# A change to a kernel

A Trainium2 kernel in Tile for eight cores. Each change is traced through the code before it is run; then its result is given, and at the end why.

## The inputs

From the reference program:

~~~python
kernel_name = 'mk_vit_tower_cls_d1_tok_img1024_r4_82cc04'
~~~

The reference program's inputs, by name, type and shape, before any split over the cores:

~~~text
x: bfloat16 [8, 1, 512, 256]
cls_tok: bfloat16 [1, 1, 256]
L0_tok_w_qkv: bfloat16 [768, 256]
L0_tok_b_qkv: bfloat16 [768]
L0_tok_w_out: bfloat16 [256, 256]
L0_tok_b_out: bfloat16 [256]
L0_attn_a_params: bfloat16 [128]
L0_attn_B_w: bfloat16 [256, 256]
L0_attn_C_w: bfloat16 [256, 256]
L0_attn_D: bfloat16 [256]
L0_ffn_Wg_s: bfloat16 [512, 256]
L0_ffn_Wu_s: bfloat16 [512, 256]
L0_ffn_Wd_s: bfloat16 [256, 512]
L0_ffn_Wg: bfloat16 [8, 512, 256]
L0_ffn_Wu: bfloat16 [8, 512, 256]
L0_ffn_Wd: bfloat16 [8, 256, 512]
L0_ffn_Wr: bfloat16 [8, 256]
L0_ffn_rb: bfloat16 [8]
~~~

## The kernel

This version passes the check below.

~~~python
import math
import numpy as np
import ml_dtypes
import concourse.bass as bass
import concourse.tile as tile
from concourse import mybir
BF = mybir.dt.bfloat16
F32 = mybir.dt.float32
I32 = mybir.dt.int32
AF = mybir.ActivationFunctionType
ALU = mybir.AluOpType
AX = mybir.AxisListType
GROUPS = [list(range(8))]
SAFE_NORM2 = 288.0
SPARSE_FROM = 1
def input_shard_spec():
    return {"x": (("core_a", "core_b", "hbm"), None, None, None)}
def _split_bf16(a, parts):
    out, r = [], np.asarray(a, np.float64)
    for _ in range(parts):
        p = r.astype(np.float32).astype(ml_dtypes.bfloat16)
        out.append(p)
        r = r - p.astype(np.float64)
    return out
def _constants():
    f = np.arange(128)
    n = np.arange(256)
    ang = 2 * np.pi * np.outer(n, f) / 256
    fwd = np.concatenate([np.cos(ang), -np.sin(ang)], axis=1)
    fwd[:, 128] = (-1.0) ** n
    inv = 2.0 * np.concatenate([np.cos(ang), -np.sin(ang)], axis=1) / 256
    inv[:, 0] = 1.0 / 256
    inv[:, 128] = (-1.0) ** n / 256
    sn = -2.0 * np.sin(2 * np.pi * np.outer(np.arange(1, 129), f) / 256)
    sn[127] = 0.0
    sn[:, 0] = 0.0
    p, m = np.arange(128)[:, None], np.arange(32)[None, :]
    sel = [((m == 4 * i + p // 32) & (p % 32 < 16)) for i in range(8)]
    cols = [np.eye(128).astype(ml_dtypes.bfloat16)]
    cols += _split_bf16(sn, 3)
    cols += [np.concatenate(sel, axis=1).astype(ml_dtypes.bfloat16)]
    cols += [np.tile(np.arange(1, 129), (128, 1)).astype(ml_dtypes.bfloat16)]
    for m in (fwd, inv):
        for part in _split_bf16(m, 2):
            cols += [part[:128], part[128:]]
    return np.ascontiguousarray(np.concatenate(cols, axis=1))
def kernel(tc: tile.TileContext, ins: dict, outs: list) -> None:
    nc = tc.nc
    out = outs[0]
    consts_np = _constants()
    cdram = nc.inline_tensor(consts_np, name="consts")
    with tc.sbuf_pool(name="w", bufs=1) as wp, tc.sbuf_pool(name="work", bufs=2) as sp, \
            tc.psum_pool(name="big", bufs=5) as pbig, tc.psum_pool(name="half", bufs=1) as phalf:
        halves = phalf.tile([128, 2, 256], F32, name="halves")
        ybank = phalf.tile([128, 512], F32, name="ybank")
        pvbank = phalf.tile([128, 512], F32, name="pvbank")
        free = [0, 1]
        def misc():
            i = free.pop(0)
            return i, halves[:, i, :]
        def acquire():
            while not free:
                yield now[0] + 0.1
            return misc()
        def big():
            return pbig.tile([128, 512], F32, name="big", tag="big")
        zeros = wp.tile([128, 512], BF, name="zeros")
        nc.vector.memset(zeros[:], 0.0)
        dummy = wp.tile([128, 1], F32, name="dummy")
        nc.scalar.activation(dummy[:], zeros[:, 0:1], AF.Exp)
        bpad = wp.tile([1, 2, 16, 32], BF, name="bpad")
        nc.gpsimd.memset(bpad[:], 0.0)
        nc.gpsimd.memset(bpad[:, 1, :, 16:17], 1.0)
        wqp = wp.tile([128, 2, 16, 32], BF, name="wqp")
        wkp = wp.tile([128, 2, 16, 32], BF, name="wkp")
        nc.vector.memset(wqp[:], 0.0)
        nc.vector.memset(wkp[:], 0.0)
        ones = wp.tile([128, 128], BF, name="ones")
        nc.vector.memset(ones[:], 1.0)
        mhalf = wp.tile([128, 1], F32, name="mhalf")
        nc.vector.memset(mhalf[:], -0.5)
        V = wp.tile([128, 4, 16, 17], BF, name="V")
        nc.vector.memset(V[:], 1.0)
        QZ = wp.tile([128, 4, 4, 4, 128], BF, name="QZ")
        head = wp.tile([128, 4], F32, name="head")
        nc.gpsimd.memset(head[:], 0.0)
        for j in range(4):
            nc.gpsimd.memset(head[32 * j:32 * (j + 1), j:j + 1], 1.0)
        warm = big()
        for i in range(10):
            nc.tensor.matmul(warm[:], zeros[:, 0:128], zeros[:], start=True, stop=True)
        xT = wp.tile([128, 2, 512], BF, name="xT")
        wq = wp.tile([128, 2, 768], BF, name="wq")
        nc.sync.dma_start_transpose(xT[:], ins["x"][0, 0])
        nc.sync.dma_start_transpose(wq[:], ins["L0_tok_w_qkv"][:, :])
        brow = wp.tile([1, 768], BF, name="brow")
        nc.scalar.dma_start(out=brow[:], in_=ins["L0_tok_b_qkv"][:].unsqueeze(0))
        cst = wp.tile([128, consts_np.shape[1]], BF, name="cst")
        nc.sync.dma_start(out=cst[:, 0:896], in_=cdram[:, 0:896])
        pcol = wp.tile([128, 1], BF, name="pcol")
        nc.scalar.dma_start(out=pcol[:], in_=ins["L0_attn_a_params"][:].unsqueeze(1))
        borow = wp.tile([1, 256], BF, name="borow")
        nc.scalar.dma_start(out=borow[:], in_=ins["L0_tok_b_out"][:].unsqueeze(0))
        rbrow = wp.tile([1, 8], BF, name="rbrow")
        nc.scalar.dma_start(out=rbrow[:], in_=ins["L0_ffn_rb"][:].unsqueeze(0))
        clsrow = wp.tile([1, 256], BF, name="clsrow")
        nc.scalar.dma_start(out=clsrow[:], in_=ins["cls_tok"][0])
        wr = wp.tile([8, 256], BF, name="wr")
        nc.scalar.dma_start(out=wr[:], in_=ins["L0_ffn_Wr"][:, :])
        dcol = wp.tile([128, 2], BF, name="dcol")
        with nc.allow_non_contiguous_dma(reason="256 elements"):
            nc.gpsimd.dma_start(out=dcol[:], in_=ins["L0_attn_D"][:].rearrange("(k p) -> p k", p=128))
        bw = wp.tile([128, 2, 256], BF, name="bw")
        nc.sync.dma_start(out=bw[:], in_=ins["L0_attn_B_w"][:, :].rearrange("(k p) d -> p k d", p=128))
        nc.sync.dma_start(out=cst[:, 896:], in_=cdram[:, 896:])
        woT = wp.tile([128, 2, 256], BF, name="woT")
        nc.sync.dma_start_transpose(woT[:], ins["L0_tok_w_out"][:, :])
        cT = wp.tile([128, 2, 256], BF, name="cT")
        nc.sync.dma_start_transpose(cT[:], ins["L0_attn_C_w"][:, :])
        WG = wp.tile([128, 9, 2, 512], BF, name="WG")
        WU = wp.tile([128, 9, 2, 512], BF, name="WU")
        WD = wp.tile([128, 9, 4, 256], BF, name="WD")
        for e in range(9):
            nc.sync.dma_start_transpose(WG[:, e], ins["L0_ffn_Wg_s"][:, :] if e == 0 else ins["L0_ffn_Wg"][e - 1])
            nc.sync.dma_start_transpose(WU[:, e], ins["L0_ffn_Wu_s"][:, :] if e == 0 else ins["L0_ffn_Wu"][e - 1])
            nc.sync.dma_start_transpose(WD[:, e], ins["L0_ffn_Wd_s"][:, :] if e == 0 else ins["L0_ffn_Wd"][e - 1])
        wg, wu, wd = ([w[:, e] for e in range(9)] for w in (WG, WU, WD))
        ident = cst[:, 0:128]
        number = cst[:, 768:776]
        sn = [cst[:, 128 * (1 + i):128 * (2 + i)] for i in range(3)]
        sel = [cst[:, 512 + 32 * i:512 + 32 * (i + 1)] for i in range(8)]
        fwd = [[cst[:, 896 + 512 * s + 256 * k:896 + 512 * s + 256 * (k + 1)] for k in range(2)] for s in range(2)]
        inv = [[cst[:, 1920 + 512 * s + 256 * k:1920 + 512 * s + 256 * (k + 1)] for k in range(2)] for s in range(2)]
        bv4 = brow[:].rearrange("p (h c) -> p h c", c=48)
        nc.gpsimd.tensor_copy(bpad[:, 0, :, 0:16], bv4[:, :, 0:16])
        nc.gpsimd.tensor_copy(bpad[:, 1, :, 0:16], bv4[:, :, 16:32])
        bvp = wp.tile([1, 256], BF, name="bvp")
        nc.gpsimd.tensor_copy(bvp[:].rearrange("p (h c) -> p h c", c=16), bv4[:, :, 32:48])
        wqv = wq[:].rearrange("p k (h c) -> p k h c", c=48)
        nc.vector.tensor_copy(wqp[:, :, :, 0:16], wqv[:, :, :, 0:16])
        nc.vector.tensor_copy(wkp[:, :, :, 0:16], wqv[:, :, :, 16:32])
        one1 = ones[0:1, 0:1]
        hf, ps = misc()
        bp2 = bpad[:].rearrange("p a (g j) c -> p (a g) (j c)", j=4)
        for i in range(8):
            nc.tensor.matmul(ps[:, i:i + 1], bp2[:, i, :], one1, start=True, stop=True)
        for k in range(2):
            nc.tensor.matmul(ps[:, 8 + k:9 + k], bvp[:, 128 * k:128 * (k + 1)], one1, start=True, stop=True)
        bcol = wp.tile([128, 10], F32, name="bcol")
        nc.vector.tensor_copy(bcol[:], ps[:, 0:10])
        bvb = wp.tile([128, 2], BF, name="bvb")
        nc.vector.tensor_copy(bvb[:], ps[:, 8:10])
        free.append(hf)
        QK = wp.tile([128, 2, 4, 512], BF, name="QK")
        def qk(g):
            for a, w in ((0, wqp), (1, wkp)):
                ps = big()
                for k in range(2):
                    nc.tensor.matmul(ps[:], w[:, k, 4 * g:4 * g + 4, :].rearrange("p h c -> p (h c)"),
                                     xT[:, k, :], start=k == 0, stop=k == 1)
                if a == 0:
                    nc.scalar.activation(QK[:, 0, g, :], ps[:], AF.Identity, bias=bcol[:, g:g + 1])
                else:
                    nc.vector.tensor_scalar(QK[:, 1, g, :], ps[:], bcol[:, 4 + g:5 + g], None, op0=ALU.add)
            for j in range(4):
                nc.vector.tensor_scalar(QZ[:, 0, g, j, :], QK[:, 0, g, 0:128], head[:, j:j + 1], None, op0=ALU.mult)
        def values(t2):
            vp = big()
            for t in range(2):
                tt = 2 * t2 + t
                for k in range(2):
                    nc.tensor.matmul(vp[:, 256 * t:256 * (t + 1)], xT[:, k, 128 * tt:128 * (tt + 1)],
                                     wqv[:, k, :, 32:48], start=k == 0, stop=k == 1)
            nc.vector.tensor_copy(V[:, 2 * t2:2 * t2 + 2, :, 0:16],
                                  vp[:].rearrange("p (t h c) -> p t h c", t=2, c=16))
        Vg = V[:].rearrange("p k (g j) c -> p k g j c", j=4)
        pvg = pvbank[:, 0:272].rearrange("p (g j c) -> p g j c", j=4, c=17)
        def weights_tile():
            return sp.tile([128, 4, 4, 128], BF, name="pt", tag="pt", bufs=4)
        def at(v, dim, i):
            key = [slice(None)] * len(v.shape)
            key[dim] = i if isinstance(i, int) else bass.ds(i, 1)
            v = v[tuple(key)]
            if not isinstance(i, int):
                names = [f"d{n}" for n in range(len(v.shape))]
                out_names = names[:dim - 1] + [f"({names[dim - 1]} {names[dim]})"] + names[dim + 1:]
                v = v.rearrange(" ".join(names) + " -> " + " ".join(out_names))
            return v
        def scores(c, g, jj, pt, qks):
            st = [big(), big()]
            for kc in range(4):
                for j2 in range(2):
                    r = 32 * (2 * jj + j2)
                    nc.tensor.matmul(st[j2][:, 128 * kc:128 * (kc + 1)], qks[r:r + 17, 1, 128 * kc:128 * (kc + 1)],
                                     qks[r:r + 17, 0, 128 * c:128 * (c + 1)], start=True, stop=True)
            for j2 in range(2):
                nc.scalar.activation(pt[:, 2 * jj + j2].rearrange("p b q -> p (b q)"), st[j2][:], AF.Exp, scale=0.25)
        def scores4(c, g, kc, pt):
            st = big()
            nc.tensor.matmul(st[:], QK[:, 1, g, 128 * kc:128 * (kc + 1)], QZ[:, c, g].rearrange("p j q -> p (j q)"), start=True, stop=True)
            nc.scalar.activation(pt[:, :, kc, :], st[:].rearrange("p (j q) -> p j q", j=4), AF.Exp, scale=0.25)
        def weigh(g, js, pt):
            for j in js:
                for kc in range(4):
                    nc.tensor.matmul(at(pvg[:, :, j, :], 1, g), pt[:, j, kc, :], at(Vg[:, kc, :, j, :], 1, g),
                                     start=kc == 0, stop=kc == 3)
        nps = ybank
        def norms(g):
            sq = sp.tile([128, 2, 512], BF, name="sq", tag="sq", bufs=2)
            nc.vector.tensor_tensor(sq[:], QK[:, :, g, :], QK[:, :, g, :], op=ALU.mult)
            for a in range(2):
                nc.tensor.matmul(nps[0:32, :], sel[2 * g + a], sq[:, a, :], start=g == 0 and a == 0, stop=g == 3 and a == 1)
        HT = wp.tile([128, 2, 256], BF, name="HT")
        lam = wp.tile([128, 16], F32, name="lam")
        tab = wp.tile([128, 2, 514], F32, name="tab")
        tmp = wp.tile([128, 2, 2, 256], F32, name="tmp")
        def s0(hp):
            if hp % 2 == 0:
                pt0.append(weights_tile())
            for kc in (0, 1):
                scores4(0, hp // 2, 2 * (hp % 2) + kc, pt0[hp // 2])
        def w0(hp):
            weigh(hp // 2, (2 * (hp % 2), 2 * (hp % 2) + 1), pt0[hp // 2])
        pt0 = []
        def spread(c, eng):
            for j in range(4):
                eng.tensor_scalar(QZ[:, c, :, j, :], QK[:, 0, :, 128 * c:128 * (c + 1)], head[:, j:j + 1], 0.0, op0=ALU.mult, op1=ALU.add)
        qk(0)
        hf, ps = misc()
        for s in range(3):
            nc.tensor.matmul(ps[:, 0:1], sn[s], pcol[:], start=s == 0, stop=s == 2)
        om, w2, den, rec, num = (lam[:, i:i + 1] for i in range(5))
        nc.vector.tensor_copy(om, ps[:, 0:1])
        free.append(hf)
        nc.vector.tensor_tensor(w2, om, om, op=ALU.mult)
        nc.vector.tensor_scalar(den, w2, 1.0, None, op0=ALU.add)
        nc.vector.reciprocal(rec, den)
        qk(1)
        s0(0)
        s0(1)
        clsf = wp.tile([1, 256], F32, name="clsf")
        nc.vector.tensor_copy(clsf[:], clsrow[:])
        mv0 = wp.tile([1, 10], F32, name="mv0")
        nc.vector.bn_stats(mv0[:, 4:10], clsf[:])
        nc.vector.bn_aggr(mv0[:, 0:2], mv0[:, 4:10])
        nc.vector.tensor_scalar(mv0[:, 2:3], mv0[:, 1:2], 1e-5, None, op0=ALU.add)
        nc.gpsimd.tensor_tensor(mv0[:, 3:4], mv0[:, 2:3], mhalf[0:1], op=ALU.pow)
        u0 = wp.tile([1, 256], BF, name="u0")
        qk(2)
        nc.vector.tensor_scalar(u0[:], clsf[:], mv0[:, 0:1], mv0[:, 3:4], op0=ALU.subtract, op1=ALU.mult)
        s0(2)
        values(0)
        s0(3)
        qk(3)
        norms(0)
        values(1)
        s0(4)
        norms(1)
        w0(0)
        s0(5)
        w0(1)
        norms(2)
        s0(6)
        norms(3)
        nmax = wp.tile([128, 2], F32, name="nmax")
        nc.vector.tensor_reduce(nmax[0:32, 0:1], nps[0:32, :], axis=AX.X, op=ALU.max)
        bad = wp.tile([128, 1], BF, name="bad")
        nc.vector.tensor_scalar(bad[0:32], nmax[0:32, 0:1], SAFE_NORM2, -1.0, op0=ALU.is_le, op1=ALU.mult)
        w0(2)
        w0(3)
        hf, fps = misc()
        nc.tensor.matmul(fps[0:1, 0:1], bad[0:32], ones[0:32, 0:1], start=True, stop=True)
        flag = wp.tile([1, 1], I32, name="flag")
        nc.vector.tensor_scalar(flag[:], fps[0:1, 0:1], 32.0, None, op0=ALU.add)
        free.append(hf)
        s0(7)
        spread(1, nc.vector)
        w0(4)
        w0(5)
        P = nc.gpsimd
        P.tensor_scalar(num, w2, -1.0, 1.0, op0=ALU.mult, op1=ALU.add)
        P.tensor_tensor(tab[:, 0, 1:2], num, rec, op=ALU.mult)
        P.tensor_tensor(num, om, rec, op=ALU.mult)
        P.tensor_scalar(tab[:, 1, 1:2], num, -2.0, 0.0, op0=ALU.mult, op1=ALU.add)
        P.memset(tab[:, 0, 0:1], 1.0)
        P.memset(tab[:, 1, 0:1], 0.0)
        def power(b):
            n = 1 << b
            for a in range(2):
                P.tensor_scalar(tmp[:, a, :, 0:n], tab[:, :, 1:n + 1], tab[:, a, n:n + 1], 0.0, op0=ALU.mult, op1=ALU.add)
            P.tensor_tensor(tab[:, 0, n + 1:2 * n + 1], tmp[:, 0, 0, 0:n], tmp[:, 1, 1, 0:n], op=ALU.subtract)
            P.tensor_tensor(tab[:, 1, n + 1:2 * n + 1], tmp[:, 0, 1, 0:n], tmp[:, 1, 0, 0:n], op=ALU.add)
        for b in range(7):
            power(b)
        gtp = big()
        for dk in range(2):
            for k in range(2):
                for s in range(2):
                    nc.tensor.matmul(gtp[:, 256 * dk:256 * (dk + 1)], bw[:, k, 128 * dk:128 * (dk + 1)], fwd[s][k],
                                     start=k == 0 and s == 0, stop=k == 1 and s == 1)
        GT = wp.tile([128, 2, 256], BF, name="GT")
        nc.vector.tensor_copy(GT[:].rearrange("p k f -> p (k f)"), gtp[:])
        pt1 = []
        def s1(g):
            if len(pt1) <= g:
                pt1.append(weights_tile())
            for kc in range(4):
                scores4(1, g, kc, pt1[g])
        s1(0)
        w0(6)
        w0(7)
        s1(1)
        unsafe = nc.values_load(flag[0:1, 0:1], min_val=0, max_val=32)
        with tc.If(unsafe > 0):
            mw = sp.tile([128, 4, 4, 4, 32], BF, name="mw", tag="xs", bufs=1)
            nc.vector.memset(mw[:], 0.0)
            with tc.For_i(0, 4, 1) as g:
                qkg = sp.tile([128, 2, 512], BF, name="qkg", bufs=1)
                nc.vector.tensor_copy(qkg[:], at(QK[:], 2, g))
                for c in range(4):
                    mx = sp.tile([128, 4], F32, name="mx")
                    for j in range(4):
                        st = big()
                        nc.tensor.matmul(st[:], qkg[32 * j:32 * j + 16, 0, 128 * c:128 * (c + 1)],
                                         qkg[32 * j:32 * j + 16, 1, :], start=True, stop=True)
                        nc.vector.tensor_reduce(mx[:, j:j + 1], st[:], axis=AX.X, op=ALU.max)
                    nc.vector.tensor_scalar(at(mw[:, c, :, :, 16], 1, g), mx[:], -1.0, None, op0=ALU.mult)
            for g in range(4):
                mp = big()
                for c in range(4):
                    nc.tensor.matmul(mp[:, 128 * c:128 * (c + 1)], mw[:, c, g].rearrange("p j c -> p (j c)"), ident,
                                     start=True, stop=True)
                nc.vector.tensor_tensor(QK[:, 0, g, :], QK[:, 0, g, :], mp[:], op=ALU.add)
            with tc.For_i(0, 4, 1) as g:
                qkg = sp.tile([128, 2, 512], BF, name="qkg", bufs=1)
                nc.vector.tensor_copy(qkg[:], at(QK[:], 2, g))
                pt = weights_tile()
                for jj in range(2):
                    scores(0, g, jj, pt, qkg)
                    weigh(g, (2 * jj, 2 * jj + 1), pt)
            spread(1, nc.vector)
            s1(0)
            s1(1)
        power(7)
        power(8)
        wrT = wp.tile([128, 2, 8], BF, name="wrT")
        biasb = wp.tile([128, 256], F32, name="biasb")
        ddiag = wp.tile([128, 2, 128], BF, name="ddiag")
        dcf = wp.tile([128, 2], F32, name="dcf")
        now = [31.0]
        T = {"pe": 31.0, "act": 31.0, "dve": 31.0, "pool": 31.0}
        slots = [31.0] * 5
        rate = [1950.0]
        def op(eng, cost, after=0.0):
            T[eng] = max(T[eng], after, now[0]) + cost
            return T[eng] + 0.2
        def pe(cols, n=1, after=0.0):
            return op("pe", max(cols / rate[0], 0.028 * n), after)
        def slot():
            slots.sort()
            return slots.pop(0)
        def prep():
            hf, ps = yield from acquire()
            for k in range(2):
                nc.tensor.matmul(ps[:], bvb[:, k:k + 1].to_broadcast([128, 128]), woT[:, k, :], start=k == 0, stop=False)
            nc.tensor.matmul(ps[:], ones[0:1, :], borow[:], start=False, stop=True)
            yield pe(768)
            nc.vector.tensor_copy(biasb[:], ps[:])
            free.append(hf)
            op("dve", 0.35)
            yield now[0] + 0.5
            htp = big()
            t = slot()
            for fk in range(2):
                for k in range(2):
                    for s in range(2):
                        nc.tensor.matmul(htp[:, 256 * fk:256 * (fk + 1)], inv[s][k][:, 128 * fk:128 * (fk + 1)], cT[:, k, :],
                                         start=k == 0 and s == 0, stop=k == 1 and s == 1)
            yield pe(2048, after=t)
            nc.vector.tensor_copy(HT[:].rearrange("p k f -> p (k f)"), htp[:])
            slots.append(op("dve", 0.6))
            yield now[0] + 0.5
            hf, ps = yield from acquire()
            ps = ps.bitcast(BF)
            for k in range(2):
                nc.tensor.transpose(ps[:, 8 * k:8 * k + 8], wr[:, 128 * k:128 * (k + 1)], ident[0:8, 0:8])
            yield pe(16, 2)
            nc.vector.tensor_copy(wrT[:].rearrange("p k e -> p (k e)"), ps[:, 0:16])
            free.append(hf)
            nc.vector.tensor_copy(dcf[:], dcol[:])
            for k in range(2):
                nc.vector.tensor_scalar(ddiag[:, k, :], ident, dcf[:, k:k + 1], None, op0=ALU.mult)
            op("dve", 0.4)
            prepared[0] = True
        prepared = [False]
        def layernorm(src, n, tag):
            st = sp.tile([128, 6], F32, name="bnst", tag="bnst" + tag)
            mv = sp.tile([128, 4], F32, name="mv", tag="mv" + tag)
            nc.vector.bn_stats(st[0:n], src)
            nc.vector.bn_aggr(mv[0:n, 0:2], st[0:n])
            nc.vector.tensor_scalar(mv[0:n, 2:3], mv[0:n, 1:2], 1e-5, None, op0=ALU.add)
            nc.gpsimd.tensor_tensor(mv[0:n, 3:4], mv[0:n, 2:3], mhalf[0:n], op=ALU.pow)
            yield op("pool", 0.5, op("dve", 0.6) + 0.3)
            u = sp.tile([128, 256], BF, name="u", tag="u" + tag)
            nc.vector.tensor_scalar(u[0:n], src, mv[0:n, 0:1], mv[0:n, 3:4], op0=ALU.subtract, op1=ALU.mult)
            yield op("dve", 0.35) + 0.1
            return u
        def transposed(u, n, tag):
            hf, tp = yield from acquire()
            tp = tp.bitcast(BF)
            for k in range(2):
                nc.tensor.transpose(tp[:, n * k:n * (k + 1)] if n > 1 else tp[:, 2 * k:2 * k + 1],
                                    u[0:n, 128 * k:128 * (k + 1)], ident[0:n, 0:n])
            yield pe(256)
            uT = sp.tile([128, 2, n], BF, name="uT", tag="uT" + tag, bufs=4 if tag == "b" else 2)
            src = tp[:, 0:2 * n].rearrange("p (k t) -> p k t", k=2) if n > 1 else tp[:, 0:4].rearrange("p (k t) -> p k t", k=2)[:, :, 0:1]
            nc.vector.tensor_copy(uT[:], src)
            free.append(hf)
            yield op("dve", 0.2) + 0.1
            return uT
        done = [0]
        carry = wp.tile([128, 2, 513], F32, name="carry")
        def recurrence(uT, h, t0, n, tag):
            hf, zp = yield from acquire()
            z = zp[:, 0:2 * n].rearrange("p (a t) -> p a t", a=2)
            for a in range(2):
                for k in range(2):
                    nc.tensor.matmul(zp[:, a * n:(a + 1) * n], GT[:, k, 128 * a:128 * (a + 1)], uT[:, k, :], start=k == 0, stop=k == 1)
            yield pe(4 * n, 4)
            while done[0] < t0:
                yield now[0] + 0.1
            cs = carry[:, :, t0:t0 + n]
            hh = sp.tile([128, 2, n], BF, name="hh", tag="hh" + tag)
            if t0 == 0:
                nc.vector.tensor_copy(cs, z)
                nc.vector.tensor_copy(hh[:], z)
                free.append(hf)
                done[0] = n
                yield op("dve", 0.14) + 0.1
            else:
                m1 = sp.tile([128, 2, n], F32, name="m1", tag="m1")
                m2 = sp.tile([128, 2, n], F32, name="m2", tag="m2")
                tcv, tsv = (tab[:, a, t0:t0 + n].unsqueeze(1).to_broadcast([128, 2, n]) for a in range(2))
                nc.vector.tensor_tensor(m1[:], z, tcv, op=ALU.mult)
                nc.vector.tensor_tensor(m2[:], z, tsv, op=ALU.mult)
                free.append(hf)
                n1 = sp.tile([128, 2, n], F32, name="n1", tag="n1")
                n2 = sp.tile([128, 2, n], F32, name="n2", tag="n2")
                for a in range(2):
                    nc.vector.tensor_tensor_scan(cs[:, a, :], m1[:, a, :], m2[:, 1 - a, :], carry[:, a, t0 - 1:t0], op0=ALU.add,
                                                 op1=ALU.subtract if a else ALU.add)
                    nc.gpsimd.tensor_tensor(n2[:, a, :], cs[:, a, :], tab[:, 1, t0:t0 + n], op=ALU.mult)
                done[0] = t0 + n
                nc.vector.tensor_tensor(n1[:], cs, tcv, op=ALU.mult)
                t = op("dve", 1.9)
                yield op("pool", 0.4, t - 0.35)
                for a in range(2):
                    nc.vector.tensor_tensor(hh[:, a, :], n1[:, a, :], n2[:, 1 - a, :], op=ALU.add if a else ALU.subtract)
                yield op("dve", 0.4) + 0.1
            while not prepared[0]:
                yield now[0] + 0.1
            hf, yp = yield from acquire()
            for k in range(2):
                nc.tensor.matmul(yp[0:n, :], hh[:, k, :], HT[:, k, :], start=k == 0, stop=False)
            for k in range(2):
                nc.tensor.matmul(yp[0:n, 128 * k:128 * (k + 1)], uT[:, k, :], ddiag[:, k, :], start=False, stop=k == 1)
            yield pe(768)
            h2 = sp.tile([128, 256], F32, name="h2", tag="h2" + tag, bufs=4 if n > 1 else 1)
            nc.vector.tensor_tensor(h2[0:n], yp[0:n, :], h, op=ALU.add)
            free.append(hf)
            op("dve", 0.35)
            return h2
        def router(xT_, n, tag):
            hf, lp = yield from acquire()
            for k in range(2):
                nc.tensor.matmul(lp[0:n, 0:8], xT_[:, k, :], wrT[:, k, :], start=k == 0, stop=False)
            nc.tensor.matmul(lp[0:n, 0:8], ones[0:1, 0:n], rbrow[:], start=False, stop=True)
            yield pe(24, 3)
            lg = sp.tile([128, 8], F32, name="lg", tag="lg" + tag)
            nc.vector.tensor_copy(lg[0:n], lp[0:n, 0:8])
            free.append(hf)
            sg = sp.tile([128, 8], F32, name="sg", tag="sg" + tag)
            top = sp.tile([128, 8], F32, name="top", tag="top" + tag)
            nc.vector.max(top[0:n], lg[0:n])
            t = op("dve", 0.21)
            nc.scalar.activation(sg[0:n], lg[0:n], AF.Tanh, scale=0.5)
            yield op("act", 0.1, t)
            nc.vector.tensor_scalar(sg[0:n], sg[0:n], 0.5, 0.5, op0=ALU.mult, op1=ALU.add)
            cw = sp.tile([128, 8], BF, name="cw", tag="cw" + tag)
            nc.vector.scalar_tensor_tensor(cw[0:n], lg[0:n], top[0:n, 1:2], sg[0:n], op0=ALU.is_ge, op1=ALU.mult)
            yield op("dve", 0.3) + 0.1
            return cw
        def arrival(e):
            return 21.0 + 3.53 * e
        def cls_chain():
            u0T = yield from transposed(u0, 1, "0")
            h2 = yield from recurrence(u0T, clsf[:], 0, 1, "0")
            x20 = yield from layernorm(h2[0:1], 1, "1")
            x2T0 = yield from transposed(x20, 1, "1")
            cw0 = yield from router(x2T0, 1, "0")
            while (0, 1) not in ready:
                yield now[0] + 0.1
            yield ready[0, 1] + 1.0
            late = wp.tile([128, 2, 1], BF, name="late")
            nc.vector.tensor_copy(late[:], xss[0][:, 7, :, 0:1])
            nc.vector.tensor_copy(late[:], x2T0[:])
            yield op("dve", 0.15)
            pid = nc.tensor.partition_id()
            own, quarter = pid + 1, pid % 4
            hf, ps = yield from acquire()
            nc.tensor.matmul(ps[:, 0:1], ones[0:1, :], cw0[0:1, bass.ds(pid, 1)], start=True, stop=True)
            pe(8, 3)
            cwb0 = wp.tile([128, 5], F32, name="cwb0")
            nc.vector.memset(cwb0[:], 0.25)
            nc.vector.tensor_scalar(cwb0[:, 0:4], ps[:, 0:1].to_broadcast([128, 4]), 0.5, None, op0=ALU.mult)
            free.append(hf)
            op("dve", 0.15)
            def row(w, e):
                return w[:, bass.ds(e, 1)].rearrange("p a k n -> p (a k) n")
            gp = pvbank[:, 272:402]
            for i in range(5):
                for a, w in ((0, WG), (1, WU)):
                    for k in range(2):
                        lhsT = row(w, own)[:, k, 128 * i:128 * (i + 1)] if i < 4 else w[:, 0, k, bass.ds(quarter * 128, 128)]
                        nc.tensor.matmul(gp[:, 64 * a + i:64 * a + i + 1], lhsT, late[:, k, :], start=k == 0, stop=k == 1)
                if i % 2:
                    yield pe(8, 24)
            yield pe(4, 12) + 0.2
            th0 = wp.tile([128, 5], F32, name="th0")
            nc.scalar.activation(th0[:], gp[:, 0:5], AF.Tanh, scale=0.5)
            yield op("act", 0.1)
            sv = wp.tile([128, 5], F32, name="sv")
            nc.vector.scalar_tensor_tensor(sv[:], th0[:], 1.0, gp[:, 0:5], op0=ALU.add, op1=ALU.mult)
            nc.vector.tensor_tensor(sv[:], sv[:], gp[:, 64:69], op=ALU.mult)
            a0 = wp.tile([128, 5], BF, name="a0")
            nc.vector.tensor_tensor(a0[:], sv[:], cwb0[:], op=ALU.mult)
            yield op("dve", 0.3) + 0.1
            for o2 in range(2):
                for i in range(5):
                    if i < 4:
                        lhsT = row(WD, own)[:, i, 128 * o2:128 * (o2 + 1)]
                    else:
                        lhsT = WD[:, 0, bass.ds(quarter, 1), 128 * o2:128 * (o2 + 1)].rearrange("p a n -> p (a n)")
                    nc.tensor.matmul(gp[:, 128 + o2:129 + o2], lhsT, a0[:, i:i + 1], start=i == 0, stop=i == 4)
                yield pe(5, 15) + 0.1
            ycol = wp.tile([128, 2], F32, name="ycol")
            nc.vector.tensor_copy(ycol[:], gp[:, 128:130])
            split(ycol, yhl)
            yield op("dve", 0.3) + 0.1
            cls[0] = h2
        def split(ycol, yhl):
            nc.vector.tensor_copy(yhl[:, 0, :], ycol[:])
            nc.vector.tensor_tensor(yhl[:, 1, :], ycol[:], yhl[:, 0, :], op=ALU.subtract)
        yhl = wp.tile([128, 2, 2], BF, name="yhl")
        cls = {}
        def cls_out():
            while not finished[0]:
                yield now[0] + 0.1
            ysum = wp.tile([128, 2], F32, name="ysum")
            nc.vector.tensor_reduce(ysum[:], cls[1][:, :, 256:260].rearrange("p r (h o) -> p o r h", h=2), axis=AX.XY, op=ALU.add)
            yhl2 = wp.tile([128, 2, 2], BF, name="yhl2")
            split(ysum, yhl2)
            hf, yr = yield from acquire()
            for o2 in range(2):
                for p in range(2):
                    nc.tensor.matmul(yr[0:1, 128 * o2:128 * (o2 + 1)], yhl2[:, p, o2:o2 + 1], ident, start=p == 0, stop=p == 1)
            o0 = wp.tile([1, 256], BF, name="o0")
            nc.vector.tensor_tensor(o0[:], yr[0:1, :], cls[0][0:1], op=ALU.add)
            free.append(hf)
            nc.scalar.dma_start(out=out[:, 0:1, :].rearrange("b o d -> o b d"), in_=o0[:].unsqueeze(1).to_broadcast([1, 8, 256]))
        h2s, x2Ts, xss = {}, {}, {}
        pvbusy = [False]
        def chain(c):
            pvv = pvbank[:, 0:272].rearrange("p (h c) -> p h c", c=17)
            vals = sp.tile([128, 256], BF, name="vals", bufs=3)
            rs = sp.tile([128, 16], F32, name="rs")
            nc.vector.reciprocal(rs[:], pvv[:, :, 16])
            nc.vector.tensor_tensor(vals[:].rearrange("p (h c) -> p h c", c=16), pvv[:, :, 0:16],
                                    rs[:].unsqueeze(2).to_broadcast([128, 16, 16]), op=ALU.mult)
            pvbusy[0] = False
            yield op("dve", 0.6) + 0.1
            vT = yield from transposed(vals, 128, "v")
            hf, ho = yield from acquire()
            for k in range(2):
                nc.tensor.matmul(ho[:], vT[:, k, :], woT[:, k, :], start=k == 0, stop=k == 1)
            yield pe(512)
            h = sp.tile([128, 256], F32, name="h")
            nc.vector.tensor_tensor(h[:], ho[:], biasb[:], op=ALU.add)
            free.append(hf)
            op("dve", 0.35)
            u = yield from layernorm(h[:], 128, "a")
            uT = yield from transposed(u, 128, "a")
            h2 = yield from recurrence(uT, h[:], 1 + 128 * c, 128, "a")
            x2 = yield from layernorm(h2[:], 128, "b")
            x2T = yield from transposed(x2, 128, "b")
            h2s[c], x2Ts[c] = h2, x2T
            cw = yield from router(x2T, 128, "a")
            if c >= SPARSE_FROM:
                hf, ps = yield from acquire()
                nc.tensor.matmul(ps[:, 0:8], ones[:], cw[:], start=True, stop=True)
                yield pe(8)
                v = sp.tile([128, 8], F32, name="v")
                key = sp.tile([128, 8], F32, name="key")
                nc.vector.scalar_tensor_tensor(key[:], ps[:, 0:8], 0.0, number, op0=ALU.is_gt, op1=ALU.mult)
                free.append(hf)
                nc.vector.max(v[:], key[:])
                ids = sp.tile([1, 8], I32, name="ids")
                nc.vector.tensor_copy(ids[:], v[0:1])
                pick = sp.tile([128, 8, 8], F32, name="pick")
                nc.vector.tensor_tensor(pick[:], v[:].unsqueeze(2).to_broadcast([128, 8, 8]), number.unsqueeze(1).to_broadcast([128, 8, 8]), op=ALU.is_equal)
                nc.vector.tensor_tensor(pick[:], pick[:], cw[:].unsqueeze(1).to_broadcast([128, 8, 8]), op=ALU.mult)
                cwp = sp.tile([128, 8], F32, name="cwp")
                nc.vector.tensor_reduce(cwp[:], pick[:], axis=AX.X, op=ALU.add)
                yield op("dve", 0.6)
                routes[c] = ids, cwp
                return
            xs = sp.tile([128, 8, 2, 128], BF, name="xs", tag="xs", bufs=1)
            xss[c] = xs
            for half in range(2):
                cb = big()
                t = slot()
                for e in range(4):
                    nc.tensor.matmul(cb[:, 128 * e:128 * (e + 1)], cw[:, 4 * half + e:4 * half + e + 1].to_broadcast([128, 128]), ident, start=True, stop=True)
                yield pe(512, after=t)
                for k in range(2):
                    nc.vector.tensor_tensor(xs[:, 4 * half:4 * half + 4, k, :], cb[:].rearrange("p (e t) -> p e t", e=4),
                                            x2T[:, k, :].unsqueeze(1).to_broadcast([128, 4, 128]), op=ALU.mult)
                slots.append(op("dve", 1.2))
                ready[c, half] = T["dve"] + 0.2
                yield now[0]
        ready, routes = {}, {}
        def space():
            return [big(), big()], *(sp.tile([128, 512], BF, name=n, tag=n, bufs=b) for n, b in (("sgl", 3), ("th", 2), ("act", 4)))
        def shared_up(c):
            yield max(arrival(0), T["pe"] - 0.4)
            gu = [big(), big()]
            sg = sp.tile([128, 512], BF, name="sgl", bufs=3)
            ac = sp.tile([128, 512], BF, name="act", bufs=4)
            t = [slot(), slot()]
            ends = []
            for a, w in ((0, wg[0]), (1, wu[0])):
                for i in range(4):
                    for k in range(2):
                        nc.tensor.matmul(gu[a][:, 128 * i:128 * (i + 1)], w[:, k, 128 * i:128 * (i + 1)], x2Ts[c][:, k, :], start=k == 0, stop=k == 1)
                ends.append(pe(1024, after=t[a]))
            t = silu_gate(gu, sg, ac[:], ends)
            begun[c] = ac[:].rearrange("p (i t) -> p i t", i=4), t
        def silu_gate(gu, sg, av, ends):
            if attending[0]:
                th = sp.tile([128, 512], F32, name="th", tag="th", bufs=2)
                nc.scalar.activation(th[:], gu[0][:], AF.Tanh, scale=0.5)
                t = op("act", 0.48, ends[0])
                nc.vector.scalar_tensor_tensor(sg[:], th[:], 1.0, gu[0][:], op0=ALU.add, op1=ALU.mult)
                slots.append(op("dve", 0.6, t))
                nc.vector.scalar_tensor_tensor(av, sg[:], 0.5, gu[1][:], op0=ALU.mult, op1=ALU.mult)
            else:
                nc.scalar.activation(sg[:], gu[0][:], AF.Silu)
                t = op("act", 0.48, ends[0])
                slots.append(t)
                nc.vector.tensor_tensor(av, sg[:], gu[1][:], op=ALU.mult)
            t = op("dve", 0.6, max(t, ends[1]))
            slots.append(t)
            return t
        def load_ids(c):
            E = mybir.EngineType
            ids = routes[c][0]
            why = "a 0/1 mask times the numbers 1 to 8: between 0 and 8"
            _, first = nc.values_load_multi_w_load_instructions(ids[0:1, 0:4], engines=[E.PE], min_val=0, max_val=8, skip_runtime_bounds_check_because=why)
            loaded[c] = first
        begun, loaded = {}, {}
        def row(w, e):
            return w[:, bass.ds(e, 1)].rearrange("p a k n -> p (a k) n")
        def up(c, e, n, s):
            gu, sg, at_, ac = s
            for a, w in ((0, WG), (1, WU)):
                wv = row(w, e)
                for k in range(2):
                    nc.tensor.matmul(gu[a][:], x2Ts[c][:, k, :], wv[:, k, :], start=k == 0, stop=k == 1)
            nc.scalar.activation(sg[:], gu[0][:], AF.Silu)
            nc.vector.scalar_tensor_tensor(at_[:], gu[1][:], routes[c][1][:, n:n + 1], sg[:], op0=ALU.mult, op1=ALU.mult)
        def turn(s, half):
            for i in range(4):
                nc.tensor.transpose(half[1].bitcast(BF)[:, 128 * i:128 * (i + 1)], s[2][:, 128 * i:128 * (i + 1)], ident)
            nc.scalar.copy(s[3][:], half[1].bitcast(BF))
        def down(yp, e, s, first=False, last=False):
            wv = row(WD, e)
            for i in range(4):
                nc.tensor.matmul(yp, s[3][:, 128 * i:128 * (i + 1)], wv[:, i, :], start=first and i == 0, stop=last and i == 3)
        def rest(chunks):
            E = mybir.EngineType
            why = "a 0/1 mask times the numbers 1 to 8, or a sum of such: between 0 and 16"
            engines = [E.PE, E.Activation, E.DVE]
            def number_of(c, i, to):
                return nc.values_load(routes[c][0][0:1, i:i + 1], engines=to, min_val=0, max_val=8, skip_runtime_bounds_check_because=why)
            def pair(c, x, n):
                a, b, y = space(), space(), big()
                x2 = number_of(c, n + 1, [E.PE])
                up(c, x, n, a)
                up(c, x2, n + 1, b)
                turn(a, half)
                turn(b, half)
                down(y[:, 0:256], x, a, first=True)
                down(y[:, 0:256], x2, b, last=True)
                nc.vector.tensor_tensor(h2s[c][:], h2s[c][:], y[:, 0:256], op=ALU.add)
            def chunk(c, x):
                pair(c, x, 4)
                z = number_of(c, 6, engines)
                with tc.If(z > 0):
                    pair(c, z, 6)
            half = yield from acquire()
            if len(chunks) == 1:
                x = number_of(chunks[0], 4, engines)
                with tc.If(x > 0):
                    chunk(chunks[0], x)
            else:
                any_ = sp.tile([1, 1], I32, name="any")
                nc.vector.tensor_tensor(any_[:], *(routes[c][0][0:1, 4:5] for c in chunks), op=ALU.add)
                x = nc.values_load(any_[0:1, 0:1], engines=engines, min_val=0, max_val=16, skip_runtime_bounds_check_because=why)
                with tc.If(x > 0):
                    for c in chunks:
                        x = number_of(c, 4, engines)
                        with tc.If(x > 0):
                            chunk(c, x)
            free.append(half[0])
        def experts_sparse(c, yp):
            while c not in routes:
                yield now[0] + 0.1
            load_ids(c)
            first = loaded[c]
            due = {}
            def up_(n):
                yield T["pe"] - 0.5
                t = [slot(), slot()]
                s.append(space())
                up(c, first[n], n, s[n])
                t = [op("act", 0.48, pe(1024, after=t[0])), pe(1024, after=t[1])]
                slots.append(t[0])
                due[n] = op("dve", 0.7, max(t))
                slots.append(due[n])
            def turn_(n):
                yield max(T["pe"] - 0.5, due[n] - 0.2)
                half = yield from acquire()
                turn(s[n], half)
                free.append(half[0])
                due[n] = op("act", 0.5, pe(512, after=due[n]))
            def down_(n, last=False):
                yield max(T["pe"] - 0.5, due[n] - 0.2)
                down(yp, first[n], s[n], last=last)
                pe(1024, after=due[n])
            s = []
            yield from up_(0)
            act, t = begun[c]
            for i in range(4):
                nc.tensor.matmul(yp, act[:, i, :], wd[0][:, i, :], start=i == 0, stop=False)
            pe(1024, after=t)
            yield from up_(1)
            yield from turn_(0)
            yield from up_(2)
            yield from turn_(1)
            yield from down_(0)
            yield from up_(3)
            yield from turn_(2)
            yield from down_(1)
            yield from down_(2)
            yield from turn_(3)
            if c == 1:
                yield from rest([1])
                while 3 not in routes:
                    yield now[0] + 0.1
                yield from rest([2, 3])
            if c + 1 in x2Ts:
                yield from shared_up(c + 1)
            yield from down_(3, True)
            yield T["pe"]
        attending = [True]
        def experts_dense(c, yp):
            acts, due = {0: begun[c][0]}, {0: begun[c][1]}
            def down(e):
                for i in range(4):
                    nc.tensor.matmul(yp[:], acts[e][:, i, :], wd[e][:, i, :], start=e == 0 and i == 0, stop=e == 8 and i == 3)
                pe(1024, after=due[e])
            for e in range(1, 9):
                while (c, (e - 1) // 4) not in ready:
                    yield now[0] + 0.1
                yield max(arrival(e), T["pe"] - 0.4, ready[c, (e - 1) // 4] - 0.3 if e else 0)
                gu = [big(), big()]
                t = [slot(), slot()]
                ends = []
                for a, w, src in ((0, wg, x2Ts[c]), (1, wu, xss[c][:, e - 1])):
                    for i in range(4):
                        for k in range(2):
                            nc.tensor.matmul(gu[a][:, 128 * i:128 * (i + 1)], w[e][:, k, 128 * i:128 * (i + 1)], src[:, k, :], start=k == 0, stop=k == 1)
                    ends.append(pe(1024, after=t[a]))
                    yield T["pe"] - 0.4
                sg = sp.tile([128, 512], BF, name="sgl", bufs=3)
                acts[e] = sp.tile([128, 4, 128], BF, name="act", bufs=4)
                due[e] = silu_gate(gu, sg, acts[e][:].rearrange("p i t -> p (i t)"), ends)
                down(e - 1)
            if c + 1 in x2Ts:
                yield from shared_up(c + 1)
            down(8)
            yield T["pe"] + 0.1
        def experts():
            for c in range(4):
                while c not in x2Ts:
                    yield now[0] + 0.1
                yp = ybank[:, 0:256]
                if c not in begun:
                    yield from shared_up(c)
                if c >= SPARSE_FROM:
                    yield from experts_sparse(c, yp)
                else:
                    yield from experts_dense(c, yp)
                o = sp.tile([128, 256 if c else 260], BF, name="o", tag="o", bufs=4)
                nc.vector.tensor_tensor(o[:, 0:256], yp[:], h2s[c][:], op=ALU.add)
                if c == 0:
                    while 0 not in cls:
                        yield now[0] + 0.1
                    nc.vector.tensor_copy(o[:, 256:260], yhl[:].rearrange("p h o -> p (h o)"))
                op("dve", 0.35)
                outq.append((c, o))
                yield now[0]
            finished[0] = True
        outq = []
        def gather(c, o):
            every = wp.tile([128, 8, 256 if c else 260], BF, name=f"every{c}")
            if c == 0:
                cls[1] = every
                nc.gpsimd.tensor_copy(every[:, 0, 0:1], x2Ts[3][:, 0, 0:1])
            with tc.collective(replica_groups=GROUPS, shared_outs=[every[:]], sems=1) as cc:
                (recv,) = cc.sems
                inc = cc.remote_dma_broadcast_einops(every[:], o[:], remote_sem=recv, repeat="R p f -> S p R f")
                cc.wait_inc(recv, inc, acquire=[every[:]])
            nc.sync.dma_start(out=out[:, 1 + 128 * c:1 + 128 * (c + 1), :].rearrange("b p d -> p b d"), in_=every[:, :, 0:256])
        def sending():
            while outq or not finished[0]:
                while not outq or 3 not in x2Ts:
                    yield now[0] + 0.1
                gather(*outq.pop(0))
                yield now[0] + 0.1
        finished = [False]
        todo = []
        def attention():
            for c in range(1, 4):
                for g in range(4):
                    if c == 1 and g < 2:
                        todo.append((c, g, pt1[g], now[0]))
                        continue
                    pt = weights_tile()
                    if g == 2 and c < 3:
                        spread(c + 1, nc.gpsimd)
                        op("pool", 2.2)
                    for kc in range(4):
                        t = pe(512, 2, after=slot())
                        scores4(c, g, kc, pt)
                        slots.append(op("act", 0.48, t))
                        if kc == 3:
                            todo.append((c, g, pt, T["act"] + 0.2))
                        yield max(T["act"] - 1.5, sorted(slots)[0] + 0.3)
            attending[0] = False
        def weighing():
            for i in range(12):
                while not todo:
                    yield now[0] + 0.1
                c, g, pt, t = todo.pop(0)
                yield t
                while g == 0 and pvbusy[0]:
                    yield now[0] + 0.1
                weigh(g, range(4), pt)
                t = pe(16 * 64, 16)
                if g == 3:
                    pvbusy[0] = True
                    start(chain(c), t)
        threads = []
        def start(g, t=0.0):
            threads.append([max(t, now[0]), len(threads), g])
        pvbusy[0] = True
        start(chain(0))
        start(cls_chain())
        start(prep(), now[0] + 0.3)
        start(weighing())
        start(attention())
        start(experts())
        start(sending())
        start(cls_out())
        while threads:
            th = min(threads, key=lambda t: t[0])
            now[0] = max(now[0], th[0])
            try:
                th[0] = max(next(th[2]), now[0])
            except StopIteration:
                threads.remove(th)
~~~

## The check

Each version is built for the chip and then run in the instruction-level simulator with its race detector on. The run must end, and the outputs must be finite and agree with the reference within bounds. A version can fail by a data race, a semaphore race, a deadlock, NaN or inf, wrong values, a read of memory that it has not written, or a refusal by the build. The simulator fills memory that was never written with NaN and refuses most reads of bytes that still belong to an earlier tile. Tile gives a tile its slot at its first write; tiles of one tag take their slots in the order in which the code first writes them, while other ready work may be reordered; a deadlock over slots is found when the kernel is built. The race detector takes semaphore waits and drains, with what follows from them, as order. Queue order serves between TensorE's matmuls and transposes, except in the row-tile case below; on another engine it does not order a compute instruction's write after an earlier compute instruction's read, whatever the distance. It also counts as data races, when nothing orders them, two engines on one PSUM bank and 32-partition quadrant, reads included; two matmuls from different row tiles of one tiling mode into one bank and quadrant; and two Pool instructions in which different Q7 cores both read or both write the same 16 partitions, the cores being counted from each operand's start partition. A wait on an engine's compute instruction covers its earlier compute instructions. Most reads of SBUF or PSUM bytes last written under another tensor's name are refused, padding included.

## Change 1, to the kernel above

~~~diff
--- before.py
+++ after.py
@@ -604,12 +604,12 @@
                 nc.vector.scalar_tensor_tensor(key[:], ps[:, 0:8], 0.0, number, op0=ALU.is_gt, op1=ALU.mult)
                 free.append(hf)
                 nc.vector.max(v[:], key[:])
-                ids = sp.tile([1, 8], I32, name="ids")
+                ids = sp.tile([1, 8], I32, name="ids", bufs=3)
                 nc.vector.tensor_copy(ids[:], v[0:1])
                 pick = sp.tile([128, 8, 8], F32, name="pick")
                 nc.vector.tensor_tensor(pick[:], v[:].unsqueeze(2).to_broadcast([128, 8, 8]), number.unsqueeze(1).to_broadcast([128, 8, 8]), op=ALU.is_equal)
                 nc.vector.tensor_tensor(pick[:], pick[:], cw[:].unsqueeze(1).to_broadcast([128, 8, 8]), op=ALU.mult)
-                cwp = sp.tile([128, 8], F32, name="cwp")
+                cwp = sp.tile([128, 8], F32, name="cwp", bufs=3)
                 nc.vector.tensor_reduce(cwp[:], pick[:], axis=AX.X, op=ALU.add)
                 yield op("dve", 0.6)
                 routes[c] = ids, cwp
@@ -688,7 +688,7 @@
                 nc.tensor.matmul(yp, s[3][:, 128 * i:128 * (i + 1)], wv[:, i, :], start=first and i == 0, stop=last and i == 3)
         def rest(chunks):
             E = mybir.EngineType
-            why = "a 0/1 mask times the numbers 1 to 8, or a sum of such: between 0 and 16"
+            why = "a 0/1 mask times the numbers 1 to 8, or a sum of such: between 0 and 24"
             engines = [E.PE, E.Activation, E.DVE]
             def number_of(c, i, to):
                 return nc.values_load(routes[c][0][0:1, i:i + 1], engines=to, min_val=0, max_val=8, skip_runtime_bounds_check_because=why)
@@ -714,8 +714,9 @@
                     chunk(chunks[0], x)
             else:
                 any_ = sp.tile([1, 1], I32, name="any")
-                nc.vector.tensor_tensor(any_[:], *(routes[c][0][0:1, 4:5] for c in chunks), op=ALU.add)
-                x = nc.values_load(any_[0:1, 0:1], engines=engines, min_val=0, max_val=16, skip_runtime_bounds_check_because=why)
+                nc.vector.tensor_tensor(any_[:], *(routes[c][0][0:1, 4:5] for c in chunks[:2]), op=ALU.add)
+                nc.vector.tensor_tensor(any_[:], any_[:], routes[chunks[2]][0][0:1, 4:5], op=ALU.add)
+                x = nc.values_load(any_[0:1, 0:1], engines=engines, min_val=0, max_val=24, skip_runtime_bounds_check_because=why)
                 with tc.If(x > 0):
                     for c in chunks:
                         x = number_of(c, 4, engines)
@@ -764,10 +765,9 @@
             yield from down_(2)
             yield from turn_(3)
             if c == 1:
-                yield from rest([1])
                 while 3 not in routes:
                     yield now[0] + 0.1
-                yield from rest([2, 3])
+                yield from rest([1, 2, 3])
             if c + 1 in x2Ts:
                 yield from shared_up(c + 1)
             yield from down_(3, True)
~~~

### Trace

1. The hunks in order.
(a) `ids` gets `bufs=3` (tag "ids", [1, 8] I32, pool default 2).
(b) `cwp` gets `bufs=3` (tag "cwp", [128, 8] F32).
(c) The string `why` says 24 in place of 16.
(d) In `rest`, `any_` is formed by two adds, the second in place, and loaded with `max_val=24`.
(e) In `experts_sparse`, `rest([1])` before the wait on `routes` is gone, and `rest([1, 2, 3])` follows that wait.

2. Hunks (a) and (b): which `routes` tiles live at once? For c = 1, `ids` takes slot 0 and `cwp` slot 0; for c = 2 both take slot 1; for c = 3 both take slot 2. The last readers of all three sets now come in or after the merged `rest`: `number_of(c, i, ...)` reads `routes[c][0]`, and `up(c, ...)` reads `routes[c][1][:, n:n + 1]`. With two slots, chunk 3's first write would have needed chunk 1's release, which lies behind a `rest` that itself needs chunk 3. Chunk 0 creates neither tile, since `c >= SPARSE_FROM` is false for it. So there are three tiles for three slots, and `bufs=3` closes that cycle.

3. Other per-chunk tiles that chunk 1's deferred `rest` accesses: `h2s[1]` and `x2Ts[1]`. The first has tag "h2a" with `bufs=4 if n > 1 else 1`, and only four chains write it. The class chain uses tag "h20". The second comes from `transposed(x2, 128, "b")` with `bufs=4 if tag == "b" else 2`, again four writers in all. Neither tag ever has to reuse a slot.
The two-slot tiles `v`, `key`, `pick`, `lg`, `sg`, `top` and `cw` are read only inside `router` or the chain itself, before `routes[c] = ids, cwp`. `rest` holds none of them.

4. Hunk (d), the operands. `*(routes[c][0][0:1, 4:5] for c in chunks[:2])` gives exactly two inputs, from chunks 1 and 2. `chunks[2]` is 3, and `routes[3]` exists because the wait loop `while 3 not in routes` precedes the call. All operands are [1, 1] I32 in SBUF at partition 0, so both inputs of each add start in quadrant 0 and no cross-quadrant case arises. The values are whole numbers from 0 to 8, and the Trainium skill says VectorE's fp32 arithmetic is exact on integers below 2^24. A sum of at most 24 is exact.

5. Is the in-place add ordered? The second add reads `any_`, which the preceding VectorE instruction wrote. On silicon, adjacency alone does not make that safe: the Trainium skill says a same-engine read-after-write can be stale with no semaphore. Here both go through the tile `any_`, whose accesses are tracked, so a wait is generated. In place over one element, the write follows that element's own read in the same instruction. The later `values_load` on PE, Activation and DVE reads the same tile and depends on the second add. There is no race and no unwritten byte; the first add writes `any_` under that name.

6. The bound: three indices of at most 8 sum to at most 24, and `max_val=24` agrees. The sum is positive exactly when some chunk has a fifth expert. If chunk 1 gives 5 and the others 0, the outer `If` is entered, `number_of(1, 4, engines)` gives 5, and chunks 2 and 3 skip theirs. If all give 0, nothing runs. `ids` slots 4 to 7 hold the fifth to eighth largest key, descending, so the guards remain right.

7. Hunk (e): can the wait on `routes[3]` fail to end, now that chunk 1's tail is not done first? Chain 3 needs `weighing`, `attention`, `recurrence` order through `done[0]`, `prepared[0]` and a half from `free`. None of these reads anything from `rest`. At the wait, `experts_sparse` holds no half, because `turn_(3)` ends with `free.append(half[0])`. The old code entered the same wait at this place, after `rest([1])`, which left `slots` and `T` untouched. Chain 1 had set `routes[1]` before this generator passed its first wait, and chain 2 feeds `done[0]` before chain 3 can finish, so `routes[2]` should be checked too.

8. Is `routes[2]` certainly set when `routes[3]` is? Chain 3's `recurrence` waits until chain 2 has set `done[0]` to 385, a whole 128-token chunk earlier. After that both run the same layernorm, transpose and router steps. Chain 3 additionally does its own scan and second matmul first. The old `rest([2, 3])` used the same implication with `routes[2]` on its first line, so a KeyError in tracing would need a timing change that the diff does not make: the removed call charged no time with `op`, and at most yielded in `acquire`.

9. Slots while the merged `rest` runs. Live before it: `s[3]`'s "act" tile, which waits for `down_(3)`. The th and sgl of `s[3]` were last read by `turn_(3)` and by `up`. A `pair` takes a and b: "act" 2 of 4, "th" 2 of 2, "sgl" 2 of 3, and "big" 2 + 2 + 1 for `y` = 5 of 5. The next `pair` needs the earlier one's tiles, whose readers all come before it in code. Chunk 1, then 2, then 3 repeat this with no change to the peak. Attention's big tiles come earlier in the code, for `routes[3]` follows attention's last scores.

10. PSUM. The open accumulation in `ybank` (first matmul `start=i == 0`, closed by `down_(3, True)`) spans `rest`. `rest` writes `y` and the gate tiles in "big" banks and transposes into the half. The Trainium skill says a group's first matmul clears bits over its own 2 KiB bank only, so `ybank` keeps its bits. `half` is acquired once and returned by `free.append(half[0])`.
The transposes do share the `halves` bank with the other half, and the Trainium skill says a transpose clears that bank's bits. Groups in the halves are traced without a yield between their matmuls, and TensorE completes in program order, so no group is cut by code position.

11. Values. Chunk 1's extra experts are added into `h2s[1]` inside `rest`, and `o` for c = 1 is formed after `experts_sparse(1)` returns. The deferral is still in time. Chunks 2 and 3 are updated before their own `o`. `down_(3)` uses `first[3]`, loaded earlier; the number of `values_load` sites is 4 + 9 before, and 1 + 12 now, and the `If` nesting stays three deep. The branch for one chunk is now unreached.

12. Space grows by one slot of 32 bytes per partition for each of two tags; that is small.

13. Weighing. The one new lifetime that could stop the kernel is chunk 1's `ids` and `cwp` held past chunk 3's writes, and `bufs=3` on both lines closes it. The riskiest new access is the in-place add on `any_`, ordered by tile tracking. No fault has been found, so the forecast is that the version passes; the remaining doubt lies in scheduling around the larger conditional block.

Verdict before the run: it passes the check (chance of passing: 90 in 100).

### Result

The version passed the check.

## Why change 1 passed

A near version deadlocked:

~~~text
concourse.bass_interp.DeadlockException: Deadlock detected!
Tile ids_1853 (needed by I-1854, InstTensorCopy from kernel.py::608) is waiting for a slot of tag 'ids' (without tag= or offset=, a tile's tag is its name) of pool 'work' (bufs=2); all of that tag's slots are held by ids_1526, ids_1752.
Tile cwp_1858 (needed by I-1859, InstTensorReduce from kernel.py::613) is waiting for a slot of tag 'cwp' (without tag= or offset=, a tile's tag is its name) of pool 'work' (bufs=2); all of that tag's slots are held by cwp_1531, cwp_1757.
If the tiles on a line above must be live at the same time, raise bufs= for their tag or give some of them another tag.
[cut]
~~~

From that version to this one:

~~~diff
--- before.py
+++ after.py
@@ -605,10 +605,10 @@
                 free.append(hf)
                 nc.vector.max(v[:], key[:])
-                ids = sp.tile([1, 8], I32, name="ids")
+                ids = sp.tile([1, 8], I32, name="ids", bufs=3)
                 nc.vector.tensor_copy(ids[:], v[0:1])
                 pick = sp.tile([128, 8, 8], F32, name="pick")
                 nc.vector.tensor_tensor(pick[:], v[:].unsqueeze(2).to_broadcast([128, 8, 8]), number.unsqueeze(1).to_broadcast([128, 8, 8]), op=ALU.is_equal)
                 nc.vector.tensor_tensor(pick[:], pick[:], cw[:].unsqueeze(1).to_broadcast([128, 8, 8]), op=ALU.mult)
-                cwp = sp.tile([128, 8], F32, name="cwp")
+                cwp = sp.tile([128, 8], F32, name="cwp", bufs=3)
                 nc.vector.tensor_reduce(cwp[:], pick[:], axis=AX.X, op=ALU.add)
                 yield op("dve", 0.6)
~~~

The easiest place to break is the lifetime of the per-chunk `ids` and `cwp` tiles.

With `rest([1, 2, 3])` after `while 3 not in routes`, chunk 1's tail reads (`routes[c][0][0:1, i:i + 1]` and `routes[c][1][:, n:n + 1]`) come after chunk 3's writes in the code. Chunk 2's come there too. Three tiles of each tag are therefore live at once. Under two slots, chunk 3's first write needs chunk 1's release, that release needs the merged `rest`, and the first condition in `rest` needs chunk 3's `ids` through `routes[chunks[2]][0][0:1, 4:5]`. That is a cycle. `bufs=3` on both lines removes it, since only chunks 1 to 3 make these tiles.

The near version's message shows this: `ids_1853`, needed by I-1854, and `cwp_1858`, needed by I-1859, wait with `bufs=2`. The holders `ids_1526`, `ids_1752`, `cwp_1531` and `cwp_1757` are likely those of chunks 1 and 2. The two versions differ only in the two `bufs=3`.

The rule, from the message, is that tiles live together need that many slots of their tag. In the starting kernel two slots sufficed because `rest([1])` needed nothing from chunk 3.

On a chip. No chip run of this version is shown, and a pass in the simulator leaves that open.

The trace in hindsight. The forecast was right, and by the right cause: step 2 decided it, naming the cycle and the two `bufs=3` that close it. Steps 3, 9 and 11 hold when recounted: four writers for four slots, five "big" tiles of five, 4 + 9 and 1 + 12 load sites.

One detail in step 8 is false: "Chain 3 additionally does its own scan and second matmul first." Chain 2 also runs its second matmul after setting `done[0]` to 385, so what is extra is the part before that point: the `m1` and `m2` products, the scan and the `n2` products. The conclusion stands. Step 6's example value cannot occur: `ids` slot 4 holds the fifth largest of distinct numbers from 1 to 8, so it is at most 4, and 24 is a safe but loose bound. The pass settles step 8's doubt about `routes[2]` and the closing doubt about scheduling around the larger conditional block, for this build and simulator run.

To carry over. When a change defers the last reads of per-chunk tiles until a later chunk's tile of the same tag has been written, count how many must be live together and compare that with the tag's `bufs`.
